# A change to a kernel

A Trainium2 kernel in raw Bass. Each change is traced through the code before it is run; then its result is given, and at the end why.

## The inputs

From the reference program:

~~~python
kernel_name = 'mk_cond_seq_d2_seqx_r8_a44a9b'
~~~

The reference program's inputs, by name, type and shape:

~~~text
x: float32 [16, 128, 128]
cond_1024: float32 [16, 128]
mask_BxS_bk1: bool [16, 128]
L0_cond_norm1_w: float32 [128]
L0_cond_film1_w: float32 [128, 256]
L0_cond_film1_b: float32 [256]
L0_cond_q_w: float32 [128, 128]
L0_cond_q_b: float32 [128]
L0_cond_k_w: float32 [128, 128]
L0_cond_k_b: float32 [128]
L0_cond_v_w: float32 [128, 128]
L0_cond_v_b: float32 [128]
L0_cond_proj_w: float32 [128, 128]
L0_cond_proj_b: float32 [128]
L0_cond_norm2_w: float32 [128]
L0_cond_film2_w: float32 [128, 256]
L0_cond_film2_b: float32 [256]
L0_cond_mlp_w1: float32 [128, 512]
L0_cond_mlp_b1: float32 [512]
L0_cond_mlp_w2: float32 [512, 128]
L0_cond_mlp_b2: float32 [128]
L1_cond_qkv_w: float32 [384, 128]
L1_cond_qkv_b: float32 [384]
L1_cond_proj_w: float32 [128, 128]
L1_cond_proj_b: float32 [128]
L1_cond_fc1_w: float32 [512, 128]
L1_cond_fc1_b: float32 [512]
L1_cond_fc2_w: float32 [128, 512]
L1_cond_fc2_b: float32 [128]
L1_cond_ada_w: float32 [768, 128]
L1_cond_ada_b: float32 [768]
~~~

## The kernel

This version passes the check below. Parts that the changes do not touch are left out, as marked.

~~~python
from contextlib import ExitStack
import concourse.bass as bass
from concourse import mybir
F32 = mybir.dt.float32
F32R = mybir.dt.float32r
BF16 = mybir.dt.bfloat16
I32 = mybir.dt.int32
ALU = mybir.AluOpType
ACT = mybir.ActivationFunctionType
AX = mybir.AxisListType
B, N, C = 16, 128, 128
H, HD = 16, 8
F = 4 * C
FC = F // C
# ... lines 15 to 23 stand in the diff
W_AT, _n = {}, 0
for _name, _size in _W:
    W_AT[_name] = _n
# ... lines 27 to 34 left out
def build(nc, x, weights, rows, mask, gates, out):
    with ExitStack() as ctx:
        def sb(name, shape, dt=F32):
            return ctx.enter_context(nc.sbuf_tensor(name, shape, dt))
        def sem(name):
            return ctx.enter_context(nc.semaphore(name))
        W = sb("W", [128, W_ALL])
        R = sb("R", [128, R_ALL])
        xs = sb("xs", [N, B, C])
        xb = sb("xb", [N, B, C])
        agg = sb("agg", [N, G, 2])
        mean = sb("mean", [N, 2, B])
        rstd = sb("rstd", [N, 4, B])
# ... lines 48 to 55 stand in the diff
        hT = [sb(f"hT{u}", [C, G, N]) for u in range(2)]
        scale = sb("scale", [C, 4, B])
        shift = sb("shift", [C, 4, B])
# ... lines 59 to 67 left out
        hid = [sb(f"hid{u}", [128, FC, G, N]) for u in range(2)]
# ... lines 69 to 84 left out
        xc = [sb(f"xc{u}", [N, C]) for u in range(4)]
        hc = [sb(f"hc{u}", [C, G, N]) for u in range(2)]
        q_sb, k_sb = pT0
        q_pad = sb("q_pad", [128, 4, B, N])
        k_pad = sb("k_pad", [128, 4, B, N])
        vx = [sb(f"vx{u}", [N, G, 8 * 64]) for u in range(2)]
        nm = [sb(f"nm{u}", [N, 16]) for u in range(2)]
        nmT = [sb(f"nmT{u}", [16, N]) for u in range(2)]
        pT = [shared[:, 4 * u:4 * u + 4] for u in range(2)]
        oT = [sb(f"oT{u}", [128, 2, N]) for u in range(2)]
        rden = [sb(f"rden{u}", [N, 16]) for u in range(2)]
        on = [sb(f"on{u}", [N, 16, HD]) for u in range(2)]
        onT = [sb(f"onT{u}", [C, N]) for u in range(2)]
        attn = [sb(f"attn{u}", [N, C]) for u in range(2)]
        gated = [sb(f"gated{u}", [N, C]) for u in range(2)]
        ps = ctx.enter_context(nc.psum_tensor("ps", [128, 8, 512], F32))
        def bank(i):
            return ps[:, i, :].rearrange("p (g n) -> p g n", g=G)
        def w(name, size=C, at=0):
            a = W_AT[name] + at
            return W[:, a:a + size]
# ... lines 106 to 108 left out
        def col(name, j):
            return w(name, 1, j)
        COL = {"q_b": 0, "k_b": 1, "v_b": 2, "n1": 3, "n2": 4, "film1": 5, "film2": 7, "mlp_b1": 9}
        COL1 = {"ada": 0, "v_b": 6, "fc1": 7, "q_b": 11, "k_b": 12}
        names = """x_in0 x_in1 x_in2 x_in3 w_film w_attn0 w_ada w_mlp0 w_block1 rows_in mask_in mask_rin gate_out gate_in y_out
            ident_ok half_ok spare_ok stats_ok film_mm film_one film_ok silu_e silu_one silu_ok
            ada_mm ada_ok gate_ok  wvp_mm wvp_ok bias_ok bcol_ok pbias_ok pad_zero aug_ok aug_out aug_in maskb_ok c_vinit
            a_pow a_xn a_xb a_T a_h a_Q a_K a_V a_qT a_kT a_v a_S a_max a_exp a_PT a_pT a_PV a_rden a_res
# ... lines 117 to 128 stand in the diff
        @block.sync
        def _(sp):
            sp.dma_start(xs[:, 0:G], x[:, 0:G]).then_inc(s["x_in0"], 16)
            for n, (a, b) in enumerate((("q", "x_end"), ("ada", "q1"), ("mlp1", "m_end"), ("q1", None))):
                a, b = W_AT[a], W_AT[b] if b else W_ALL
                sp.dma_start(W[:, a:b], weights[:, a:b]).then_inc(s[("w_attn0", "w_ada", "w_mlp0", "w_block1")[n]], 16)
# ... lines 135 to 141 left out
            for k, (to, at) in enumerate(((q_pad, MASK_ROW), (k_pad, MASK_ROW), (k_pad, MAX_ROW))):
                sp.dma_start(to[at:128:TILE].rearrange("r t b n -> r t (b n)"),
                             aug_rows[k].rearrange("b n -> (b n)").partition_broadcast(4).unsqueeze(1)
                             .broadcast_to((4, 4, B * N))).then_inc(s["aug_in"], 16)
            sp.wait_ge(s["gate_ok"], 1)
            sp.dma_start(gates, gate_rows[:].rearrange("b g c -> b (g c)")).then_inc(s["gate_out"], 16)
            sp.wait_ge(s["gate_out"], 16)
# ... lines 149 to 157 stand in the diff
            def spread_k(g):
                sp.wait_ge(s["c_k"], g + 1)
                spread(k_pad, k_sb, g, "c_ks")
            def shift(b):
                sp.wait_ge(s["c_nm"], b + 1)
                sp.dma_start(q_pad[MAX_ROW:128:TILE, :, b], nmT[b % 2][:]).then_inc(s["c_nms" + "01"[b % 2]], 16)
# ... lines 164 to 174 stand in the diff
            sp.wait_ge(s["y_out"], 5 * 16)
        @block.tensor
        def _(pe):
            mm = nc.tensor.matmul
            def transposes(dst, src, signal):
                for j in range(G):
                    ins = nc.tensor.transpose(dst[:, j], src[:, j], ident[:])
# ... lines 182 to 194 left out
            def a_scores(g):
# ... lines 196 to 198 left out
                for j in range(G):
                    ins = mm(bank(4 + 3 * u)[:, j], qT[u][:, j], kT[u][:, j], start=True, stop=True, skip_group_check=True)
# ... lines 201 to 205 left out
            def a_weighted(g):
# ... lines 207 to 209 left out
                for j in range(G):
                    ins = mm(bank(6)[:, j], pT0[g % 2][:, j], v0[g % 2][:, j], start=True, stop=True, skip_group_check=True)
                ins.then_inc(s["a_PV"], 1)
            def m_norm(p, g, t_bank):
                pe.wait_ge(s[p + "xn"], g + 1)
# ... lines 215 to 242 stand in the diff
            def project_k(g):
                mm(ps[:, K_BANK[g], :], w("k1"), hc[g % 2][:], start=True, stop=True).then_inc(s["c_K"], 1)
            def project_v(g):
                for j in range(G):
# ... lines 247 to 354 stand in the diff
                         start=(j == 0), stop=True, skip_group_check=True)
            ins.then_inc(s["film_mm"], 1)
# ... lines 357 to 359 left out
            mm(ps[:, 6, 0:C], w("vt"), w("proj"), start=True, stop=True).then_inc(s["wvp_mm"], 1)
# ... lines 361 to 367 left out
            for g in range(3):
# ... lines 369 to 376 left out
                if g == 2:
                    m_norm("b_", 0, 4)
# ... lines 379 to 385 stand in the diff
            pe.wait_ge(s["w_ada"], 16)
            pe.wait_ge(s["silu_ok"], 1)
            for n, j in enumerate((1, 4, 0, 3)):
                ins = mm(ps[:, 7, B * n:B * n + B], w("ada", C, C * j), silu[:], start=(n == 0), stop=True,
                         skip_group_check=True)
            for n, j in enumerate((2, 5)):
                mm(ps[0:B, 7, C * n + C:C * n + 2 * C], silu[:], w("ada", C, C * j), start=False, stop=True,
                   skip_group_check=True)
            pe.wait_ge(s["w_block1"], 16)
# ... lines 395 to 445 stand in the diff
            act.dma_start(W[:, 0:W_AT["q"]], weights[:, 0:W_AT["q"]]).then_inc(s["w_film"], 16)
            act.dma_start(R[:, :], rows.partition_broadcast(128)).then_inc(s["rows_in"], 16)
# ... lines 448 to 450 left out
            a(cond_e[:], w("cond", B), ACT.Exp, scale=-1.0).then_inc(s["silu_e"], 1)
            def affine(p, g, k, src):
                act.wait_ge(s[p + "T"], g + 1)
                for j in range(G):
                    b = G * g + j
                    ins = a(hT[g % 2][:, j], src[:, j], ACT.Identity, bias=shift[:, k, b:b + 1],
                            scale=scale[:, k, b:b + 1])
                ins.then_inc(s[p + "h"], 1)
# ... lines 459 to 476 left out
            for g in range(1, 4):
                a_kv(g)
                if g < 3:
                    affine("a_", g + 1, 0, bank(0))
# ... lines 481 to 507 stand in the diff
                v = ps[:, V_BANK[g], :].rearrange("n (a k d) -> n a k d", k=2, d=HD)
                slots = vx[g % 2][:].rearrange("n b (a z) -> n (b a) z", z=64)
# ... lines 510 to 584 stand in the diff
            v.memset(half[:], -0.5).then_inc(s["half_ok"], 1)
            v.memset(spare[:], 0.0).then_inc(s["spare_ok"], 1)
            v.memset(q_pad[:].rearrange("p t b n -> p (t b n)"), 0.0).then_inc(s["pad_zero"], 1)
            def statistics(k, g):
# ... lines 589 to 604 left out
                else:
                    v.tensor_copy(mean[:, 0, G * g:G * g + G], agg[:, :, 0]).then_inc(ok, 1)
                    v.tensor_scalar(ve, agg[:, :, 1], EPS, None, ALU.add).then_inc(ok, 1)
            def d_norm(g):
                dve.wait_ge(s["d_pow"], g + 1)
                if g > 1:
# ... lines 611 to 617 stand in the diff
            statistics(0, 0)
            dve.wait_ge(s["film_mm"], 1)
            for k, c in enumerate(("film1", "film2")):
                v.tensor_scalar(scale[:, k, :], ps[:, 7, 2 * B * k:2 * B * k + B], col("cols0", COL[c]), 1.0,
                                ALU.add, ALU.add).then_inc(s["film_one"], 1)
                v.tensor_scalar(shift[:, k, :], ps[:, 7, 2 * B * k + B:2 * B * k + 2 * B],
# ... lines 624 to 626 left out
                v.tensor_scalar(scale[:, k, :], scale[:, k, :], col("cols0", COL[n]), None, ALU.mult)\
# ... lines 628 to 637 left out
                v.tensor_scalar(qT[g % 2][:], bank(1), col("cols0", COL["q_b"]), C ** -0.5, ALU.add, ALU.mult)\
# ... lines 639 to 681 left out
            def b_residual(g):
                b = G * g
                dve.wait_ge(s["b_M2"], g + 1)
                dve.wait_ge(s["b_xb"], g + 1)
                v.tensor_tensor(xs[:, b:b + G], bank(5), xb[:, b:b + G], ALU.add).then_inc(s["b_res"], 1)
                dve.wait_ge(s["b_res"], g + 1)
            def d_residual(g, j, n):
# ... lines 689 to 695 stand in the diff
                v.tensor_tensor(xs[:, b:b + n], gmul[g % 2][:, rows], xb[:, b:b + n], ALU.add).then_inc(s["d_res"], 1)
            dve.wait_ge(s["ada_mm"], 1)
            for n, j in enumerate((1, 4, 0, 3)):
                dst = scale[:, 2 + n, :] if n < 2 else shift[:, n, :]
                ins = v.tensor_scalar(dst, ps[:, 7, B * n:B * n + B], col("cols1", COL1["ada"] + j),
                                      1.0 if n < 2 else 0.0, ALU.add, ALU.add)
            ins.then_inc(s["ada_ok"], 1)
            v.tensor_tensor(gate_rows[:].rearrange("b g c -> b (g c)"), ps[0:B, 7, C:3 * C], row("gate_b", 2 * C)[0:B, :],
                            ALU.add).then_inc(s["gate_ok"], 1)
            v.tensor_tensor(pbias1[:], ps[:, 7, 3 * C:4 * C], row("proj1_b"), ALU.add).then_inc(s["pbias_ok"], 1)
            b_residual(0)
            statistics(2, 0)
            def front_q(g):
# ... lines 709 to 728 stand in the diff
                v.tensor_tensor(on[b % 2][:], o[:, :, 0:HD], rden[b % 2][:].unsqueeze(2).broadcast_to((N, 16, HD)), ALU.mult)\
# ... lines 730 to 771 stand in the diff
            d_residual(3, 0, 2)
            d_residual(3, 2, 2)
        @block.gpsimd
        def _(pool):
# ... lines 776 to 778 left out
            p.affine_select(out=ident[:], in_=ident[:], compare_op=ALU.not_equal, fill=1.0, base=0,
                            pattern=[[-1, 128]], channel_multiplier=1).then_inc(s["ident_ok"], 1)
            p.memset(aug[:, 2, :], 1.0).then_inc(s["aug_ok"], 1)
            p.memset(k_pad[:].rearrange("p t b n -> p (t b n)"), 0.0).then_inc(s["pad_zero"], 1)
            def root(k, g, signal):
# ... lines 784 to 790 stand in the diff
            def bias_add(g, bias, signal):
                b = G * g
                p.tensor_tensor(xb[:, b:b + G], xs[:, b:b + G], bias.unsqueeze(1).broadcast_to((N, G, C)), ALU.add)\
                    .then_inc(signal, 1)
            def norm(k, g, p_):
# ... lines 796 to 801 left out
                for j in range(G):
                    b = G * g + j
                    ins = p.tensor_scalar(xn[g % 2][:, j], xs[:, b], rstd[:, k, b:b + 1], 0.0, ALU.mult, ALU.add)
# ... lines 805 to 808 left out
            p.tensor_scalar(bcol[:], ident[:], 0.0, col("cols0", COL["v_b"]), ALU.mult, ALU.add).then_inc(s["bcol_ok"], 1)
# ... lines 810 to 832 left out
            p.tensor_scalar(bcol1[:], ident[:], 0.0, col("cols1", COL1["v_b"]), ALU.mult, ALU.add).then_inc(s["bcol_ok"], 1)
# ... lines 834 to 845 left out
            def front_x(b):
                pool.wait_ge(s["c_pow"], b // G + 1)
                if b > 3:
                    pool.wait_ge(s["c_Tx"], b - 3)
                p.tensor_scalar(xc[b % 4][:], xs[:, b], mean[:, 0, b:b + 1], rstd[:, 2, b:b + 1], ALU.subtract, ALU.mult)\
                    .then_inc(s["c_xc"], 1)
            def prepare(b):
                p.tensor_tensor(gtmp[:, b % 2], gate[:, b, 0, :], pbias1[:], ALU.mult).then_inc(s["c_gp"], 1)
                pool.wait_ge(s["c_gp"], b + 1)
                p.tensor_tensor(xb[:, b], xs[:, b], gtmp[:, b % 2], ALU.add).then_inc(s["c_xb"], 1)
            def residual(b):
                pool.wait_ge(s["c_at"], b + 1)
                p.tensor_tensor(gated[b % 2][:], attn[b % 2][:], gate[:, b, 0, :], ALU.mult).then_inc(s["c_ga"], 1)
                pool.wait_ge(s["c_ga"], b + 1)
                pool.wait_ge(s["c_xb"], b + 1)
                p.tensor_tensor(xs[:, b], gated[b % 2][:], xb[:, b], ALU.add).then_inc(s["c_res"], 1)
            for b in range(LEAD + 1):
                if b % G == 0:
                    root(2, b // G, s["c_pow"])
# ... lines 865 to 882 stand in the diff
                p.tensor_tensor(gtmp[:], gate[:, b:b + G, 1, :], row("fc2_b").unsqueeze(1).broadcast_to((N, G, C)),
                                ALU.mult).then_inc(s["d_gp"], 1)
# ... lines 885 to 893 stand in the diff
    import concourse.bacc as bacc
    from concourse.bass_utils import run_bass_kernel_spmd
# ... lines 896 to 930 left out
~~~

## The check

Each version is built for the chip and then run in the instruction-level simulator with its race detector on. The run must end, and the outputs must be finite and agree with the reference within bounds. A version can fail by a data race, a semaphore race, a deadlock, NaN or inf, wrong values, a read of memory that it has not written, or a refusal by the build. The simulator fills memory that was never written with NaN and refuses most reads of bytes that still belong to an earlier tile.

## Change 1, to the kernel above

~~~diff
--- before.py
+++ after.py
@@ -15,9 +15,13 @@
 G = 4
 EPS = 1e-6
 MASKED = -1e9
-MASK_ROW, MAX_ROW = HD, HD + 1
-TILE = 32
+MASK_ROW, MAX_ROW = 1, 2
+TILE, STEP = 32, 4
 LEAD = 7
+S_BANK = (0, 1, 0, 4)
+T_BANK = (2, 5, 2, 3)
+UP_BANK = (0, 2, 3, 1, 4)
+DOWN_BANK = (5, 7)
 _W = [("cond", B), ("film1", 2 * C), ("film2", 2 * C), ("cols0", 16), ("q", C), ("k", C), ("vt", C),
       ("proj", C), ("x_end", 0), ("mlp1", F), ("mlp2", F), ("m_end", 0), ("ada", 6 * C),
       ("cols1", 16), ("q1", C), ("k1", C), ("v1", C), ("proj1", C), ("fc1", F), ("fc2", F)]
@@ -48,8 +52,8 @@
         var_eps = sb("var_eps", [N, 4, B])
         mean_sq = sb("mean_sq", [N, G])
         bn = sb("bn", [N, G, 6])
-        bn_c = sb("bn_c", [N, 6])
-        agg_c = sb("agg_c", [N, 2])
+        bn_c = sb("bn_c", [N, 2, 6])
+        stat = sb("stat", [N, B, 2])
         half = sb("half", [N, B])
         ident = sb("ident", [128, 128])
         xn = [sb(f"xn{u}", [N, G, C]) for u in range(2)]
@@ -117,12 +121,11 @@
             b_pow b_xn b_xb b_T b_h b_M1 b_gelu b_M2 b_res
             c_pow c_xb c_gp c_xc c_Tx c_h c_Q c_K c_V c_q c_k c_v c_qs c_ks
             c_S c_max c_NT c_nm c_nms0 c_nms1 c_T c_exp c_PV c_oT c_T2 c_rden c_on c_T3 c_onT c_pr c_at c_ga c_res c_st
-            d_pow d_xn d_xb d_T d_h d_M1 d_gelu d_M2 d_gm d_gp d_res""".split()
+            d_var d_pow d_xn d_xb d_T d_h d_M1 d_gelu d_M2 d_gm d_gp d_res""".split()
         s = {n: sem(n) for n in names}
         PER_GROUP = 2 * G + 2
         def stats_end(k, g):
             return PER_GROUP * (G * k + g + 1)
-        UP = (2, 3, 0, 1)
         K_BANK = (7, 6, 6, 6)
         V_BANK = (4, 6, 6, 6)
         block = ctx.enter_context(nc.Block())
@@ -149,9 +152,7 @@
             sp.wait_ge(s["maskb_ok"], 1)
             sp.dma_start(gate[:], gates.rearrange("b f -> (b f)").partition_broadcast(128)).then_inc(s["gate_in"], 16)
             def spread(to, of, g, signal):
-                for r in range(4):
-                    sp.dma_start(to[TILE * r:TILE * r + HD, :, G * g:G * g + G], of[TILE * r:TILE * r + TILE])\
-                        .then_inc(s[signal], 16)
+                sp.dma_start(to[0:128:STEP, :, G * g:G * g + G], of[:]).then_inc(s[signal], 16)
             def spread_q(g):
                 sp.wait_ge(s["c_q"], g + 1)
                 spread(q_pad, q_sb, g, "c_qs")
@@ -164,11 +165,11 @@
             spread_q(0)
             spread_k(0)
             for b in range(B):
+                if b % G == 0 and b // G + 1 < B // G:
+                    spread_q(b // G + 1)
+                if b % G == 1 and b // G + 1 < B // G:
+                    spread_k(b // G + 1)
                 shift(b)
-                if b + G < B and b % G == 0:
-                    spread_q(b // G + 1)
-                if b + G < B and b % G == 1:
-                    spread_k(b // G + 1)
             for n, (b, size) in enumerate(((0, G), (G, G), (2 * G, G), (3 * G, 2), (3 * G + 2, 2))):
                 sp.wait_ge(s["d_res"], n + 1)
                 sp.dma_start(out[:, b:b + size], xs[:, b:b + size]).then_inc(s["y_out"], 16)
@@ -215,28 +216,46 @@
                 if g:
                     pe.wait_ge(s[p + "h"], g)
                 transposes(bank(t_bank), xn[g % 2], s[p + "T"])
-            def m_up(p, g, w1, h_bank, chunks=range(FC), some=slice(None)):
-                for f in chunks[some]:
-                    if f == chunks[0]:
-                        pe.wait_ge(s[p + "h"], g + 1)
+            def b_up(g):
+                for f in range(FC):
+                    if f == 0:
+                        pe.wait_ge(s["b_h"], g + 1)
                     if g:
-                        pe.wait_ge(s[p + "gelu"], FC * (g - 1) + chunks.index(f) + 1)
-                    mm(ps[:, h_bank + f, :], w(w1, C, C * f), hT[g % 2][:], start=True, stop=True).then_inc(s[p + "M1"], 1)
-            def m_down(p, g, w2, o_bank, js=range(G)):
-                pe.wait_ge(s[p + "gelu"], FC * (g + 1))
-                if p == "b_" and g:
+                        pe.wait_ge(s["b_gelu"], FC * (g - 1) + f + 1)
+                    mm(ps[:, f, :], w("mlp1", C, C * f), hT[g % 2][:], start=True, stop=True).then_inc(s["b_M1"], 1)
+            def b_down(g):
+                pe.wait_ge(s["b_gelu"], FC * (g + 1))
+                if g:
                     pe.wait_ge(s["b_res"], g)
-                if p == "d_" and g > 1:
+                for j in range(G):
+                    for f in range(FC):
+                        ins = mm(bank(5)[:, j], hid[g % 2][:, f, j], w("mlp2", C, C * f),
+                                 start=(f == 0), stop=(f == FC - 1), skip_group_check=True)
+                ins.then_inc(s["b_M2"], 1)
+            def d_up(g, f):
+                n = FC * g + f
+                pe.wait_ge(s["d_h"], g + 1)
+                if n >= len(UP_BANK):
+                    pe.wait_ge(s["d_gelu"], n - len(UP_BANK) + 1)
+                mm(ps[:, UP_BANK[n % len(UP_BANK)], :], w("fc1", C, C * f), hT[g % 2][:], start=True, stop=True)\
+                    .then_inc(s["d_M1"], 1)
+            def d_down(g, o_bank, js=range(G)):
+                pe.wait_ge(s["d_gelu"], FC * (g + 1))
+                if g > 1:
                     pe.wait_ge(s["d_gm"], g - 1)
                 for j in js:
                     for f in range(FC):
-                        ins = mm(bank(o_bank)[:, j], hid[g % 2][:, f, j], w(w2, C, C * f),
+                        ins = mm(bank(o_bank)[:, j], hid[g % 2][:, f, j], w("fc2", C, C * f),
                                  start=(f == 0), stop=(f == FC - 1), skip_group_check=True)
-                    if j == G - 1 or (p == "d_" and j == G // 2 - 1):
-                        ins.then_inc(s[p + "M2"], 1)
+                    if j % 2:
+                        ins.then_inc(s["d_M2"], 1)
             def turn_x(b):
                 pe.wait_ge(s["c_xc"], b + 1)
-                nc.tensor.transpose(ps[:, 6, N * (b % G):N * (b % G) + N], xc[b % 4][:], ident[:]).then_inc(s["c_Tx"], 1)
+                if b < LEAD + 1:
+                    dst = ps[:, 6, N * (b % G):N * (b % G) + N]
+                else:
+                    dst = ps[:, 7, 2 * N:3 * N]
+                nc.tensor.transpose(dst, xc[b % 4][:], ident[:]).then_inc(s["c_Tx"], 1)
             def project_q(g):
                 pe.wait_ge(s["c_h"], G * (g + 1))
                 mm(ps[:, 6, :], w("q1"), hc[g % 2][:], start=True, stop=True).then_inc(s["c_Q"], 1)
@@ -247,108 +266,113 @@
                     ins = mm(bank(V_BANK[g])[:, j], hc[g % 2][:, j], w("v1"), start=True, stop=True,
                              skip_group_check=True)
                 ins.then_inc(s["c_V"], 1)
-            def scores(b):
-                if b % G == 0:
-                    pe.wait_ge(s["c_qs"], 64 * (b // G + 1))
-                    pe.wait_ge(s["c_ks"], 64 * (b // G + 1))
-                if b:
-                    pe.wait_ge(s["c_max"], 2 * b)
-                if b > 1:
-                    pe.wait_ge(s["c_exp"], 2 * (b - 2) + 1)
+            def score(b, r, t, to):
+                some = slice(TILE * r, TILE * r + TILE)
+                return mm(bank(to)[:, t], q_pad[some, t, b], k_pad[some, t, b], start=True, stop=True, skip_group_check=True)
+            def score_t(b, r, t, to):
+                some = slice(TILE * r, TILE * r + TILE)
+                return mm(bank(to)[:, t], k_pad[some, t, b], q_pad[some, t, b], start=True, stop=True, skip_group_check=True)
+            def whole_scores(b):
                 for t in range(4):
                     for r in range(4):
-                        some = slice(TILE * r, TILE * r + TILE)
-                        ins = mm(bank(r)[:, t], q_pad[some, t, b], k_pad[some, t, b], start=True, stop=True,
-                                 skip_group_check=True)
-                ins.then_inc(s["c_S"], 1)
-            def scores_t(b):
-                pe.wait_ge(s["c_nms" + "01"[b % 2]], 16 * (b // 2 + 1))
-                if b + 1 < B:
-                    pe.wait_ge(s["c_max"], 2 * (b + 1) + 1)
-                else:
-                    pe.wait_ge(s["c_exp"], 2 * (b - 1) + 1)
-                if b == 0:
-                    pe.wait_ge(s["b_res"], 4)
-                    pe.wait_ge(s["c_v"], 1)
-                else:
-                    pe.wait_ge(s["c_oT"], b)
+                        ins = score(b, r, t, r)
+                        if t == 3 and r % 2:
+                            ins.then_inc(s["c_S"], 1)
+            def whole_scores_t(b, banks):
                 for t in range(4):
                     for r in range(4):
-                        some = slice(TILE * r, TILE * r + TILE)
-                        ins = mm(bank((0, 1, 4, 5)[r])[:, t], k_pad[some, t, b], q_pad[some, t, b], start=True, stop=True,
-                                 skip_group_check=True)
-                ins.then_inc(s["c_T"], 1)
+                        ins = score_t(b, r, t, banks[r])
+                        if t == 3 and r > 1:
+                            ins.then_inc(s["c_T"], 1)
+            def slot(b, e):
+                r, q = 2 * e, 2 - 2 * e
+                for t in range(4):
+                    score(b, r, t, S_BANK[r])
+                    score_t(b - 2, q, t, T_BANK[q])
+                    one = score(b, r + 1, t, S_BANK[r + 1])
+                    two = score_t(b - 2, q + 1, t, T_BANK[q + 1])
+                one.then_inc(s["c_S"], 1)
+                two.then_inc(s["c_T"], 1)
+            def shifted(b):
+                pe.wait_ge(s["c_nms" + "01"[b % 2]], 16 * (b // 2 + 1))
+            def first_slot(b):
+                if b % G == 0:
+                    pe.wait_ge(s["c_qs"], 16 * (b // G + 1))
+                    pe.wait_ge(s["c_ks"], 16 * (b // G + 1))
+                shifted(b - 2)
+                pe.wait_ge(s["c_max"], 4 * (b - 1) + (4 if b == 2 else 3))
+                if b > 2:
+                    pe.wait_ge(s["c_exp"], 4 * (b - 3) + 3)
+                if b > 3:
+                    pe.wait_ge(s["c_oT"], 2 * (b - 3))
+                slot(b, 0)
+            def second_slot(b):
+                if b == 2:
+                    pe.wait_ge(s["c_v"], 1)
+                    pe.wait_ge(s["b_res"], 4)
+                pe.wait_ge(s["c_max"], 4 * b + 1)
+                pe.wait_ge(s["c_exp"], 4 * (b - 2) + 1)
+                slot(b, 1)
             def turn_maxima(b):
-                pe.wait_ge(s["c_max"], 2 * b + 2)
-                nc.tensor.transpose(ps[0:16, 7, 3 * N:4 * N], nm[b % 2][:], ident[:]).then_inc(s["c_NT"], 1)
-            def weighted(b):
-                pe.wait_ge(s["c_exp"], 2 * b + 2)
-                pe.wait_ge(s["c_v"], b // G + 1)
+                pe.wait_ge(s["c_max"], 4 * b + 4)
+                nc.tensor.transpose(ps[0:16, 6, 3 * N:4 * N], nm[b % 2][:], ident[:]).then_inc(s["c_NT"], 1)
+            def weighted(b, e, to, at=0):
                 v = vx[b // G % 2][:, b % G].rearrange("n (e j s c) -> n e j s c", e=2, j=4, s=2)
                 p = pT[b % 2].rearrange("n (e s) j q -> n e j s q", e=2)
-                for e in range(2):
-                    for s2 in range(2):
-                        for j in range(4):
-                            ins = mm(ps[32 * j:32 * j + 32, 5, N * e:N * e + N], v[:, e, j, s2], p[:, e, j, s2],
-                                     start=(s2 == 0), stop=(s2 == 1), skip_group_check=True)
+                for s2 in range(2):
+                    for j in range(4):
+                        ins = mm(ps[32 * j:32 * j + 32, to, at:at + N], v[:, e, j, s2], p[:, e, j, s2],
+                                 start=(s2 == 0), stop=(s2 == 1), skip_group_check=True)
                 ins.then_inc(s["c_PV"], 1)
             def back_a(b):
-                pe.wait_ge(s["c_oT"], b + 1)
+                pe.wait_ge(s["c_oT"], 2 * b + 2)
                 if b:
-                    pe.wait_ge(s["c_at"], b - 1 if b < B - 2 else b)
-                    pe.wait_ge(s["c_onT"], b)
+                    pe.wait_ge(s["c_on"], b)
                 for e in range(2):
-                    ins = nc.tensor.transpose(ps[:, 7, 128 * e:128 * e + 128], oT[b % 2][:, e], ident[:])
+                    ins = nc.tensor.transpose(ps[:, 6, 128 * e:128 * e + 128], oT[b % 2][:, e], ident[:])
                 ins.then_inc(s["c_T2"], 1)
             def back_b(b):
                 pe.wait_ge(s["c_on"], b + 1)
-                nc.tensor.transpose(ps[:, 7, 2 * N:3 * N], on[b % 2][:].rearrange("n h d -> n (h d)"), ident[:]).then_inc(s["c_T3"], 1)
+                if b:
+                    pe.wait_ge(s["c_at"], b)
+                nc.tensor.transpose(ps[:, 7, N:2 * N], on[b % 2][:].rearrange("n h d -> n (h d)"), ident[:]).then_inc(s["c_T3"], 1)
             def back_c(b):
                 pe.wait_ge(s["c_onT"], b + 1)
-                pe.wait_ge(s["c_nm"], min(b + 4, B))
-                mm(ps[:, 7, 3 * N:3 * N + C], onT[b % 2][:], w("proj1"), start=True, stop=True).then_inc(s["c_pr"], 1)
-            def step(b):
-                if b < B:
-                    scores(b)
-                if b >= B:
-                    back_b(b - 3)
-                    if b == B:
-                        back_c(B - 4)
-                if 0 <= b - 2 < B:
-                    weighted(b - 2)
-                if 0 <= b - 3 < B - 3:
-                    back_b(b - 3)
-                if b and b + LEAD < B:
-                    if b % G == 1:
-                        pe.wait_ge(s["c_q"], b // G + 2)
-                    elif b % G == 2:
-                        pe.wait_ge(s["c_k"], b // G + 2)
-                    elif b % G == 3:
-                        pe.wait_ge(s["c_v"], b // G + 2)
+                mm(ps[:, 7, 0:C], onT[b % 2][:], w("proj1"), start=True, stop=True).then_inc(s["c_pr"], 1)
+            def between(b):
+                g = b - 1
+                if g % G < 3 and g // G + 1 < B // G:
+                    pe.wait_ge(s[("c_q", "c_k", "c_v")[g % G]], g // G + 2)
+                if b in (13, 15):
+                    pe.wait_ge(s["d_h"], (b - 11) // 2)
+                if b >= 4:
+                    back_a(b - 4)
+                turn_maxima(b - 1)
+                if b >= 5:
+                    pe.wait_ge(s["c_onT"], b - 4)
+                if b + LEAD < B:
+                    pe.wait_ge(s["c_h"], b + LEAD)
                     turn_x(b + LEAD)
-                if 0 <= b - 4 < B - 4:
-                    back_c(b - 4)
-                if b >= B:
-                    back_c(b - 3)
-                if b == B:
-                    m_up("d_", 0, "fc1", 0, UP, slice(0, 2))
-                if 0 <= b - 1 < B:
-                    scores_t(b - 1)
-                if 0 <= b - 2 < B:
-                    back_a(b - 2)
-                if b < B:
-                    turn_maxima(b)
-                if b % G < 3 and b // G + 1 < B // G:
-                    g = b // G + 1
-                    pe.wait_ge(s["c_h"], min(b + LEAD + 1, B))
-                    if b % G == 0:
-                        project_q(g)
-                    elif b % G == 1:
-                        pe.wait_ge(s["c_q"], g + 1)
-                        project_k(g)
-                    else:
-                        pe.wait_ge(s["c_k"], g + 1)
-                        project_v(g)
+                if b >= 5:
+                    back_c(b - 5)
+            def behind(b):
+                pe.wait_ge(s["c_max"], 4 * b + 2)
+                pe.wait_ge(s["c_exp"], 4 * (b - 2) + 2)
+                if b >= 3:
+                    pe.wait_ge(s["c_v"], (b - 3) // G + 1)
+                    weighted(b - 3, 0, 1)
+                    weighted(b - 3, 1, 3)
+                if b + LEAD < B:
+                    pe.wait_ge(s["c_h"], b + LEAD + 1)
+                if b >= 4:
+                    back_b(b - 4)
+                project(b)
+            def project(b):
+                g = b // G + 1
+                if g < B // G and b % G < 3:
+                    if b:
+                        pe.wait_ge(s["c_nm"], b)
+                    (project_q, project_k, project_v)[b % G](g)
             pe.wait_ge(s["w_film"], 16)
             for j in range(4):
                 ins = mm(ps[:, 7, B * j:B * j + B], w(("film1", "film2")[j // 2], C, C * (j % 2)), w("cond", B),
@@ -379,7 +403,7 @@
                 a_scores(g + 1)
                 a_weighted(g)
             pe.wait_ge(s["w_mlp0"], 16)
-            m_up("b_", 0, "mlp1", 0)
+            b_up(0)
             a_turn(3)
             m_norm("b_", 1, 4)
             a_weighted(3)
@@ -395,51 +419,105 @@
             pe.wait_ge(s["bcol_ok"], 2)
             mm(ps[:, 7, 3 * C:4 * C], bcol1[:], w("proj1"), start=False, stop=True, skip_group_check=True)\
                 .then_inc(s["ada_mm"], 1)
-            m_down("b_", 0, "mlp2", 5)
-            m_up("b_", 1, "mlp1", 0)
+            b_down(0)
+            b_up(1)
             m_norm("b_", 2, 4)
-            m_up("b_", 2, "mlp1", 0)
+            b_up(2)
             m_norm("b_", 3, 4)
             pe.wait_ge(s["a_res"], B)
             for b in range(G):
                 turn_x(b)
-            m_down("b_", 1, "mlp2", 5)
+            b_down(1)
             project_q(0)
             pe.wait_ge(s["pbias_ok"], 1)
             project_k(0)
-            m_up("b_", 3, "mlp1", 0)
+            b_up(3)
             project_v(0)
-            m_down("b_", 2, "mlp2", 5)
+            b_down(2)
             pe.wait_ge(s["c_q"], 1)
             for b in range(G, 2 * G):
                 turn_x(b)
-            m_down("b_", 3, "mlp2", 5)
-            pe.wait_ge(s["c_vinit"], 4)
             pe.wait_ge(s["aug_in"], 3 * 16)
             pe.wait_ge(s["b_gelu"], FC * 4)
-            for b in range(B):
-                step(b)
+            pe.wait_ge(s["c_qs"], 16)
+            pe.wait_ge(s["c_ks"], 16)
+            whole_scores(0)
+            b_down(3)
+            pe.wait_ge(s["c_vinit"], 4)
+            pe.wait_ge(s["c_k"], 1)
+            pe.wait_ge(s["c_h"], 2 * G)
+            turn_maxima(0)
+            whole_scores(1)
+            pe.wait_ge(s["c_nm"], 1)
+            project_q(1)
+            turn_x(LEAD + 1)
+            pe.wait_ge(s["c_q"], 2)
+            project(1)
+            for b in range(2, B):
+                first_slot(b)
+                between(b)
+                second_slot(b)
+                behind(b)
+                if b in (12, 14):
+                    pe.wait_ge(s["c_nm"], b)
+                    pe.wait_ge(s["c_on"], b - 3)
+                    m_norm("d_", (b - 12) // 2, 6)
+            shifted(B - 2)
+            pe.wait_ge(s["c_max"], 4 * B)
+            pe.wait_ge(s["c_exp"], 4 * (B - 2))
+            pe.wait_ge(s["c_oT"], 2 * (B - 3))
+            whole_scores_t(B - 2, (0, 5, 2, 3))
+            back_a(B - 4)
+            turn_maxima(B - 1)
+            back_c(B - 5)
             pe.wait_ge(s["c_v"], B // G)
-            m_norm("d_", 0, 6)
-            pe.wait_ge(s["c_max"], 2 * B)
-            step(B)
-            m_norm("d_", 1, 6)
-            pe.wait_ge(s["c_exp"], 2 * B - 1)
-            m_up("d_", 0, "fc1", 0, UP, slice(2, 4))
-            step(B + 1)
-            m_up("d_", 1, "fc1", 0, UP, slice(0, 2))
-            step(B + 2)
-            m_up("d_", 1, "fc1", 0, UP, slice(2, 4))
+            weighted(B - 3, 0, 1)
+            weighted(B - 3, 1, 4)
+            back_b(B - 4)
+            pe.wait_ge(s["c_exp"], 4 * (B - 2) + 3)
+            d_up(0, 0)
+            shifted(B - 1)
+            pe.wait_ge(s["c_oT"], 2 * (B - 2))
+            whole_scores_t(B - 1, (1, 4, 2, 3))
+            back_a(B - 3)
+            back_c(B - 4)
+            pe.wait_ge(s["c_exp"], 4 * (B - 1))
+            weighted(B - 2, 0, 5)
+            weighted(B - 2, 1, 5, N)
+            back_b(B - 3)
+            pe.wait_ge(s["c_exp"], 4 * (B - 1) + 1)
+            d_up(0, 1)
+            pe.wait_ge(s["c_exp"], 4 * (B - 1) + 2)
+            d_up(0, 2)
+            pe.wait_ge(s["c_exp"], 4 * B)
+            pe.wait_ge(s["c_oT"], 2 * (B - 1))
+            weighted(B - 1, 0, 5)
+            weighted(B - 1, 1, 5, N)
+            d_up(0, 3)
+            back_a(B - 2)
+            back_c(B - 3)
+            back_b(B - 2)
+            d_up(1, 0)
+            back_a(B - 1)
+            back_c(B - 2)
+            d_up(1, 1)
+            back_b(B - 1)
+            d_up(1, 2)
+            d_up(1, 3)
+            back_c(B - 1)
+            d_down(0, 5)
             m_norm("d_", 2, 6)
+            for f in range(FC):
+                d_up(2, f)
+            m_norm("d_", 3, 6)
             pe.wait_ge(s["c_at"], B)
-            m_down("d_", 0, "fc2", 7)
-            m_up("d_", 2, "fc1", 0, UP)
-            m_norm("d_", 3, 6)
-            m_down("d_", 1, "fc2", 5)
-            m_up("d_", 3, "fc1", 0, UP)
-            m_down("d_", 2, "fc2", 7)
-            m_down("d_", 3, "fc2", 5, range(2))
-            m_down("d_", 3, "fc2", 6, range(2, 4))
+            d_down(1, 7)
+            for f in range(FC):
+                d_up(3, f)
+            d_down(2, 5)
+            d_down(3, 7, range(2))
+            pe.wait_ge(s["d_h"], 4)
+            d_down(3, 6, range(2, 4))
         @block.scalar
         def _(act):
             a = nc.scalar.activation
@@ -481,27 +559,28 @@
                 else:
                     affine("b_", 0, 1, bank(4))
                 a_exp(g)
-            def gelus(p, g, func, bcols, bat, h_bank, chunks=range(FC), some=slice(None)):
-                for f in chunks[some]:
-                    act.wait_ge(s[p + "M1"], FC * g + chunks.index(f) + 1)
+            def b_gelus(g):
+                for f in range(FC):
+                    act.wait_ge(s["b_M1"], FC * g + f + 1)
                     if g > 1:
-                        act.wait_ge(s[p + "M2"], (g - 1) * (2 if p == "d_" else 1))
-                    a(hid[g % 2][:, f], bank(h_bank + f), func, bias=col(bcols, bat + f)).then_inc(s[p + "gelu"], 1)
-            gelus("b_", 0, ACT.Gelu, "cols0", COL["mlp_b1"], 0)
+                        act.wait_ge(s["b_M2"], g - 1)
+                    a(hid[g % 2][:, f], bank(f), ACT.Gelu, bias=col("cols0", COL["mlp_b1"] + f)).then_inc(s["b_gelu"], 1)
+            b_gelus(0)
             affine("b_", 1, 1, bank(4))
-            gelus("b_", 1, ACT.Gelu, "cols0", COL["mlp_b1"], 0)
+            b_gelus(1)
             affine("b_", 2, 1, bank(4))
-            gelus("b_", 2, ACT.Gelu, "cols0", COL["mlp_b1"], 0)
+            b_gelus(2)
             affine("b_", 3, 1, bank(4))
             def front_h(b):
                 act.wait_ge(s["c_Tx"], {0: G, G: LEAD + 1}.get(b, b + 1))
                 act.wait_ge(s["ada_ok"], 1)
-                a(hc[b // G % 2][:, b % G], bank(6)[:, b % G], ACT.Identity, bias=shift[:, 2, b:b + 1],
+                src = ps[:, 6, N * (b % G):N * (b % G) + N] if b < LEAD + 1 else ps[:, 7, 2 * N:3 * N]
+                a(hc[b // G % 2][:, b % G], src, ACT.Identity, bias=shift[:, 2, b:b + 1],
                   scale=scale[:, 2, b:b + 1]).then_inc(s["c_h"], 1)
             def front_k(g):
                 act.wait_ge(s["c_K"], g + 1)
                 if g:
-                    act.wait_ge(s["c_ks"], 64 * g)
+                    act.wait_ge(s["c_ks"], 16 * g)
                 a(k_sb[:], bank(K_BANK[g]), ACT.Identity, bias=col("cols1", COL1["k_b"])).then_inc(s["c_k"], 1)
             def front_v(g):
                 act.wait_ge(s["c_V"], g + 1)
@@ -510,75 +589,96 @@
                 for k in range(2):
                     ins = a(slots[:, :, 48 * k:48 * k + HD], v[:, :, k], ACT.Copy)
                 ins.then_inc(s["c_v"], 1)
-            def weights_of(b, e):
-                act.wait_ge(s["c_T"], b + 1)
-                a(pT[b % 2][:, 2 * e:2 * e + 2], ps[:, 4 * e:4 * e + 2, :].rearrange("n r (t q) -> n r t q", t=4),
-                  ACT.Exp, scale=HD ** -0.5).then_inc(s["c_exp"], 1)
+            def weights_of(b, r, of):
+                act.wait_ge(s["c_T"], 2 * b + (1 if b < B - 2 and r > 1 or r == 2 else 2))
+                a(pT[b % 2][:, r], bank(of), ACT.Exp, scale=HD ** -0.5).then_inc(s["c_exp"], 1)
             def turned_o(b):
                 act.wait_ge(s["c_T3"], b + 1)
                 if b:
                     act.wait_ge(s["c_pr"], b)
-                a(onT[b % 2][:], ps[:, 7, 2 * N:3 * N], ACT.Copy).then_inc(s["c_onT"], 1)
-            def back_o(b):
-                act.wait_ge(s["c_PV"], b + 1)
-                a(oT[b % 2][:], ps[:, 5, 0:2 * N].rearrange("p (e n) -> p e n", e=2), ACT.Copy).then_inc(s["c_oT"], 1)
+                a(onT[b % 2][:], ps[:, 7, N:2 * N], ACT.Copy).then_inc(s["c_onT"], 1)
+            def back_o(b, e, of, at=0):
+                act.wait_ge(s["c_PV"], 2 * b + (e + 1 if b < B - 2 else 2))
+                a(oT[b % 2][:, e], ps[:, of, at:at + N], ACT.Copy).then_inc(s["c_oT"], 1)
             def projected(b):
                 act.wait_ge(s["c_pr"], b + 1)
                 if b > 1:
                     act.wait_ge(s["c_ga"], b - 1)
-                a(attn[b % 2][:], ps[:, 7, 3 * N:3 * N + C], ACT.Copy).then_inc(s["c_at"], 1)
+                a(attn[b % 2][:], ps[:, 7, 0:C], ACT.Copy).then_inc(s["c_at"], 1)
             def step(b):
-                if 0 <= b - 2 < B - 1:
-                    weights_of(b - 2, 1)
-                if b % G == 2 and b // G + 1 < B // G:
+                if b >= 2:
+                    weights_of(b - 2, 2, T_BANK[2])
+                    weights_of(b - 2, 3, T_BANK[3])
+                if b >= 5:
+                    projected(b - 5)
+                if 0 < b and b + LEAD < B:
+                    front_h(b + LEAD)
+                if b >= 2:
+                    weights_of(b - 2, 0, T_BANK[0])
+                    weights_of(b - 2, 1, T_BANK[1])
+                if b >= 3:
+                    back_o(b - 3, 0, 1)
+                    back_o(b - 3, 1, 3)
+                if b >= 4:
+                    turned_o(b - 4)
+                if b % G == 1 and b // G + 1 < B // G:
                     front_k(b // G + 1)
-                elif b % G == 3 and b // G + 1 < B // G:
+                elif b % G == 2 and b // G + 1 < B // G:
                     front_v(b // G + 1)
-                if b == B:
-                    projected(B - 4)
-                if b >= B:
-                    turned_o(b - 3)
-                if 0 <= b - 2 < B:
-                    back_o(b - 2)
-                if 0 <= b - 3 < B - 3:
-                    turned_o(b - 3)
-                if 0 <= b - 4 < B - 4:
-                    projected(b - 4)
-                if b and b + LEAD < B:
-                    front_h(b + LEAD)
-                if b >= B:
-                    projected(b - 3)
-                if 0 <= b - 1 < B:
-                    weights_of(b - 1, 0)
-            gelu = ACT.Gelu_apprx_tanh
-            def d_gelus(g, some=slice(None)):
-                gelus("d_", g, gelu, "cols1", COL1["fc1"], 0, UP, some)
+            def d_gelu(g, f):
+                n = FC * g + f
+                act.wait_ge(s["d_M1"], n + 1)
+                if g > 1:
+                    act.wait_ge(s["d_M2"], (g - 1) * 2)
+                a(hid[g % 2][:, f], bank(UP_BANK[n % len(UP_BANK)]), ACT.Gelu_apprx_tanh, bias=col("cols1", COL1["fc1"] + f))\
+                    .then_inc(s["d_gelu"], 1)
             for b in range(G):
                 front_h(b)
             front_k(0)
-            gelus("b_", 3, ACT.Gelu, "cols0", COL["mlp_b1"], 0)
+            b_gelus(3)
             act.wait_ge(s["c_vinit"], 2)
             front_v(0)
             for b in range(G, 2 * G):
                 front_h(b)
             act.wait_ge(s["spare_ok"], 1)
             a(spare[:], spare[:], ACT.Exp)
-            for b in range(B):
+            for b in range(1, B):
                 step(b)
-            affine("d_", 0, 3, bank(6))
-            step(B)
-            weights_of(B - 1, 1)
-            affine("d_", 1, 3, bank(6))
-            d_gelus(0, slice(0, 1))
-            step(B + 1)
-            d_gelus(0, slice(1, 2))
-            step(B + 2)
-            d_gelus(0, slice(2, 4))
-            d_gelus(1)
-            affine("d_", 2, 3, bank(6))
-            d_gelus(2)
-            affine("d_", 3, 3, bank(6))
-            d_gelus(3)
+                if b in (12, 14):
+                    affine("d_", (b - 12) // 2, 3, bank(6))
+            weights_of(B - 2, 2, 2)
+            weights_of(B - 2, 3, 3)
+            weights_of(B - 2, 0, 0)
+            weights_of(B - 2, 1, 5)
+            projected(B - 5)
+            back_o(B - 3, 0, 1)
+            back_o(B - 3, 1, 4)
+            turned_o(B - 4)
+            weights_of(B - 1, 2, 2)
+            weights_of(B - 1, 3, 3)
+            weights_of(B - 1, 0, 1)
+            weights_of(B - 1, 1, 4)
+            projected(B - 4)
+            back_o(B - 2, 0, 5)
+            back_o(B - 2, 1, 5, N)
+            turned_o(B - 3)
+            d_gelu(0, 0)
+            back_o(B - 1, 0, 5)
+            back_o(B - 1, 1, 5, N)
+            projected(B - 3)
+            d_gelu(0, 1)
+            turned_o(B - 2)
+            d_gelu(0, 2)
+            projected(B - 2)
+            d_gelu(0, 3)
+            turned_o(B - 1)
+            projected(B - 1)
+            for f in range(FC):
+                d_gelu(1, f)
+            for g in (2, 3):
+                affine("d_", g, 3, bank(6))
+                for f in range(FC):
+                    d_gelu(g, f)
         @block.vector
         def _(dve):
             v = nc.vector
@@ -611,7 +711,7 @@
                     dve.wait_ge(s["d_T"], g - 1)
                 for j in range(G):
                     b = G * g + j
-                    ins = v.tensor_scalar(xn[g % 2][:, j], xs[:, b], mean[:, 1, b:b + 1], rstd[:, 3, b:b + 1],
+                    ins = v.tensor_scalar(xn[g % 2][:, j], xs[:, b], stat[:, b, 0:1], rstd[:, 3, b:b + 1],
                                           ALU.subtract, ALU.mult)
                 ins.then_inc(s["d_xn"], 1)
             dve.wait_ge(s["x_in0"], 16)
@@ -689,7 +789,7 @@
                 b = G * g + j
                 dve.wait_ge(s["d_M2"], 2 * g + (j + n) // 2)
                 rows = slice(j, j + n)
-                o = bank(6 if n < G and j else (7, 5)[g % 2])[:, rows]
+                o = bank(6 if n < G and j else DOWN_BANK[g % 2])[:, rows]
                 v.tensor_tensor(gmul[g % 2][:, rows], o, gate[:, b:b + n, 1, :], ALU.mult).then_inc(s["d_gm"], 1)
                 dve.wait_ge(s["d_gm"], g + 1 + j // 2)
                 dve.wait_ge(s["d_xb"], g + 1)
@@ -709,20 +809,17 @@
                 dve.wait_ge(s["c_Q"], g + 1)
                 dve.wait_ge(s["maskb_ok"], 1)
                 if g:
-                    dve.wait_ge(s["c_qs"], 64 * g)
+                    dve.wait_ge(s["c_qs"], 16 * g)
                 v.scalar_tensor_tensor(out=q_sb[:], in0=bank(6), scalar=col("cols1", COL1["q_b"]),
                                        in1=mask_b[:, G * g:G * g + G], op0=ALU.add, op1=ALU.mult).then_inc(s["c_q"], 1)
-            def maxima(b):
-                dve.wait_ge(s["c_S"], b + 1)
-                for e in range(2):
-                    v.tensor_reduce(nm[b % 2][:, 8 * e:8 * e + 8],
-                                    ps[:, 2 * e:2 * e + 2, :].rearrange("n r (t k) -> n (r t) k", t=4), AX.X, ALU.max,
-                                    negate=True).then_inc(s["c_max"], 1)
+            def maximum(b, r, of):
+                dve.wait_ge(s["c_S"], 2 * b + 1 + r // 2)
+                v.tensor_reduce(nm[b % 2][:, 4 * r:4 * r + 4], bank(of), AX.X, ALU.max, negate=True).then_inc(s["c_max"], 1)
             def turned_max(b):
                 dve.wait_ge(s["c_NT"], b + 1)
-                v.tensor_copy(nmT[b % 2][:], ps[0:16, 7, 3 * N:4 * N]).then_inc(s["c_nm"], 1)
+                v.tensor_copy(nmT[b % 2][:], ps[0:16, 6, 3 * N:4 * N]).then_inc(s["c_nm"], 1)
             def normalise(b):
-                o = ps[:, 7, 0:256].rearrange("n (h z) -> n h z", z=16)
+                o = ps[:, 6, 0:256].rearrange("n (h z) -> n h z", z=16)
                 dve.wait_ge(s["c_T2"], b + 1)
                 v.reciprocal(rden[b % 2][:], o[:, :, HD]).then_inc(s["c_rden"], 1)
                 dve.wait_ge(s["c_rden"], b + 1)
@@ -730,42 +827,49 @@
                     .then_inc(s["c_on"], 1)
             def next_statistics(b):
                 dve.wait_ge(s["c_res"], b + 1)
-                v.bn_stats(bn_c[:], xs[:, b]).then_inc(s["c_st"], 1)
-                dve.wait_ge(s["c_st"], 4 * b + 1)
-                v.bn_aggr(agg_c[:], bn_c[:]).then_inc(s["c_st"], 1)
-                dve.wait_ge(s["c_st"], 4 * b + 2)
-                v.tensor_scalar(var_eps[:, 3, b:b + 1], agg_c[:, 1:2], EPS, None, ALU.add).then_inc(s["c_st"], 1)
-                v.tensor_copy(mean[:, 1, b:b + 1], agg_c[:, 0:1]).then_inc(s["c_st"], 1)
+                v.bn_stats(bn_c[:, b % 2], xs[:, b]).then_inc(s["c_st"], 1)
+                dve.wait_ge(s["c_st"], 2 * b + 1)
+                v.bn_aggr(stat[:, b], bn_c[:, b % 2]).then_inc(s["c_st"], 1)
             def step(b):
-                if b < B:
-                    maxima(b)
-                    turned_max(b)
-                if 0 <= b - 2 < B:
-                    normalise(b - 2)
+                maximum(b, 0, S_BANK[0])
+                turned_max(b - 1)
+                maximum(b, 1, S_BANK[1])
+                if b >= 4:
+                    normalise(b - 4)
+                maximum(b, 2, S_BANK[2])
+                maximum(b, 3, S_BANK[3])
                 if b % G == 0 and b // G + 1 < B // G:
                     front_q(b // G + 1)
-                if 0 <= b - 5 < B and b < B:
+                if b >= 5:
                     next_statistics(b - 5)
-                if b >= B:
-                    if b == B:
-                        next_statistics(B - 5)
-                    next_statistics(b - 4)
             b_residual(1)
             front_q(0)
             statistics(2, 1)
             b_residual(2)
             statistics(2, 2)
+            for r in range(4):
+                maximum(0, r, r)
+            turned_max(0)
             b_residual(3)
+            for r in range(4):
+                maximum(1, r, r)
+            front_q(1)
             statistics(2, 3)
-            for b in range(B - 1):
+            for b in range(2, B):
                 step(b)
-            d_norm(0)
-            step(B - 1)
-            d_norm(1)
-            for b in range(B, B + 4):
-                step(b)
-                if b == B + 1:
-                    d_norm(2)
+                if b in (11, 13):
+                    d_norm((b - 11) // 2)
+            turned_max(B - 1)
+            normalise(B - 4)
+            next_statistics(B - 5)
+            normalise(B - 3)
+            next_statistics(B - 4)
+            d_norm(2)
+            normalise(B - 2)
+            next_statistics(B - 3)
+            normalise(B - 1)
+            next_statistics(B - 2)
+            next_statistics(B - 1)
             d_norm(3)
             for g in range(3):
                 d_residual(g, 0, G)
@@ -784,7 +888,10 @@
                 if k < 3:
                     pool.wait_ge(s["stats_ok"], stats_end(k, g))
                 else:
-                    pool.wait_ge(s["c_st"], 4 * G * (g + 1))
+                    pool.wait_ge(s["c_st"], 2 * G * (g + 1))
+                    p.tensor_scalar(var_eps[:, k, G * g:G * g + G], stat[:, G * g:G * g + G, 1], 1.0, EPS, ALU.mult, ALU.add)\
+                        .then_inc(s["d_var"], 1)
+                    pool.wait_ge(s["d_var"], g + 1)
                 pool.wait_ge(s["half_ok"], 1)
                 p.tensor_tensor(rstd[:, k, G * g:G * g + G], var_eps[:, k, G * g:G * g + G], half[:, 0:G], ALU.pow)\
                     .then_inc(signal, 1)
@@ -865,18 +972,6 @@
                 front_x(b)
             pool.wait_ge(s["gate_in"], 16)
             pool.wait_ge(s["pbias_ok"], 1)
-            for b in range(B + 3):
-                if b + LEAD + 1 < B:
-                    if (b + LEAD + 1) % G == 0:
-                        root(2, (b + LEAD + 1) // G, s["c_pow"])
-                    front_x(b + LEAD + 1)
-                if b < B:
-                    prepare(b)
-                for k in (b - 4,) if b < B else (B - 4, B - 3) if b == B else (b - 3,):
-                    if k >= 0:
-                        residual(k)
-                        if k % G == 0 and k:
-                            root(3, k // G - 1, s["d_pow"])
             def d_bias(g):
                 b = G * g
                 pool.wait_ge(s["c_res"], b + G)
@@ -885,9 +980,29 @@
                 pool.wait_ge(s["d_gp"], g + 1)
                 p.tensor_tensor(xb[:, b:b + G], xs[:, b:b + G], gtmp[:], ALU.add).then_inc(s["d_xb"], 1)
                 pool.wait_ge(s["d_xb"], g + 1)
-            d_bias(0)
+            for b in range(B):
+                if b + LEAD + 1 < B:
+                    if (b + LEAD + 1) % G == 0:
+                        root(2, (b + LEAD + 1) // G, s["c_pow"])
+                    front_x(b + LEAD + 1)
+                prepare(b)
+                if b >= 5:
+                    residual(b - 5)
+                if b in (9, 13):
+                    root(3, (b - 9) // G, s["d_pow"])
+                if b == 11:
+                    pool.wait_ge(s["c_xb"], b + 1)
+                    d_bias(0)
+            pool.wait_ge(s["c_xb"], B)
+            residual(B - 5)
+            d_bias(1)
+            residual(B - 4)
+            root(3, 2, s["d_pow"])
+            residual(B - 3)
+            residual(B - 2)
+            residual(B - 1)
             root(3, 3, s["d_pow"])
-            for g in range(1, 4):
+            for g in (2, 3):
                 d_bias(g)
 def kernel(**inputs):
     import numpy as np
~~~

### Trace

1. Inventory.
- Constants: MASK_ROW/MAX_ROW become 1/2, STEP is 4, and bank tables S_BANK, T_BANK, UP_BANK, DOWN_BANK appear. `bn_c` gains a slot; `stat` and semaphore `d_var` are new.
- SP: `spread` is one DMA (+16, was 64), and the spreads move ahead of `shift`.
- PE: `m_up`/`m_down` split. `slot` interleaves score(b) with score_t(b-2). `between`/`behind` place back_a and turn_maxima (bank 6), turn_x, back_b and back_c (bank 7), weighted (banks 1, 3). The tail is written out.
- ACT: exps per row tile, `back_o` per half, d affines inside the loop.
- DVE: `maximum` per tile, statistics to `stat`, d_norm 0 and 1 after steps 11 and 13.
- Pool: variance via `d_var`; `residual(b - 5)`; roots and d_bias(0) inside the loop.

2. Spread layout. `to[0:128:STEP, ...]` is [32,4,G,N] and `of[:]` is [128,G,N]. Source partition 4i+t lands at partition 4i, column t. The old form put channel 32r+4k+t at partition 32r+k; now it is 32r+4k in the same row tile. Spread rows are multiples of 4 and rows 1, 2 mod 32 stay for mask and max. Both operands move alike, so the dot product is kept. The other rows are zeroed through `pad_zero`.

3. DMA counts. c_qs is waited at 16*(b//G+1), and front_q(g) waits 16*g before rewriting q_sb; front_k does the same with c_ks, so one DMA at a time fills each. For c_nms0/1, shift(b+2) needs turn_maxima(b+2) in between(b+3), behind first_slot(b+2), which waits for shift(b). Two in flight never share a count, and nmT is free before its rewrite.

4. Do different row tiles meet in one bank? slot(b,0) writes 0,1 (scores) and 2,3 (transposed); slot(b,1) writes 0,4 and 2,5. Bank 0 passes from tile 0 to tile 2 behind `c_max, 4 * b + 1`; bank 2 from tile 2 to tile 0 behind `c_exp, 4 * (b - 2) + 1`. The Trainium skill's PSUM page makes different row tiles in one bank a collision; these waits separate them.

5. first_slot reuse, b=5. Bank 0: maximum(4,2) is c_max 19 = 4*4+3. Bank 2: exps run 2,3,0,1, so tile 0 of block 2 is c_exp 11 = 4*2+3. Banks 1 and 3 held weighted(1), read by back_o(1), and `c_oT` 4 covers it. At b=2, c_max 8 clears whole_scores(1). At b=3 no weighted has run. Bank 4 at b=2 follows c_v 1, bank 5 follows b_res 4.

6. behind(b) puts weighted(b-3) in banks 1 and 3 after c_max 4b+2 and c_exp 4(b-2)+2, exactly the readers of score tile 1 and T tile 3. pT[b%2] is rewritten only after c_T from slot(b), issued after weighted(b-4).

7. Bank 6, DVE reads against PE writes. back_a(b-4), then turn_maxima(b-1), both write it. Could normalise(b-4) read while turn_maxima writes? DVE's order is maximum(b,0), turned_max(b-1) waiting c_NT b, then normalise, so both writes are done. project(b) waits c_nm b, and for b≥4 back_b(b-4) has waited c_on b-3. The next `between` waits on c_q, c_k or c_v for that projection. Without a projection, back_a waits c_on.

8. Bank 7. After turn_x(b+7) comes back_c(b-5) with no wait on front_h. ACT runs projected(b-5), waiting c_pr, before front_h(b+7), so the read follows the write. back_b waits c_h b+8 and c_at; the next `between` waits c_onT b-4 before turn_x. At b=2,3,4 the c_h b+7 wait guards bank 7.

9. hc and vx. front_v(2) in ACT step 6 rewrites vx[0], last read by weighted(3) in behind(6). project_v(2) is issued after it there and c_V 3 gates the copy. front_h(12) needs turn_x(12) in between(5), after project_v(1) in behind(2).

10. Startup cycle? whole_scores(0) needs c_ks 16, from front_k(0), which ACT runs before b_gelus(3). b_down(3) needs b_res 3, done before DVE's maximum(0,·). turned_max(0) needs turn_maxima(0), after b_down(3). project_q(1) needs c_nm 1, front_q(1) then frees spread_q(1), then shift(0), which first_slot(2) wants. front_k(1) in ACT step 1 needs project(1), issued before first_slot(2). No cycle.

11. Middle trip b=8: front_q(3) on DVE waits project_q(3) in behind(8), whose c_h 16 comes from front_h(15) in ACT step 8. SP's spread_q(3) holds back shift(8), not needed until first_slot(10). Pool's residual(3) needs projected(3) from back_c(3) in between(8). These advance.

12. Early d work. root(3,0) at Pool b=9 waits c_st 8, reached in DVE step 8; root(3,1) at b=13 waits 16, reached in step 12. `stat` is complete first, and `d_var` gates the power. d_norm(0) follows step 11. m_norm(0) writes bank 6 after c_nm 12 and c_on 9, and between(13) waits d_h 1; the second pair is closed by d_h 2 at b=15.

13. d_bias(0) at b=11 overwrites all of gtmp and xb[0:4]: `c_xb, b + 1` and c_res 4 (residual(3), b=8) precede, and its d_xb wait precedes prepare(12). d_bias(1) follows c_xb 16.

14. Tail banks. T(14) uses 0,5,2,3 after c_max 64, c_exp 56, c_oT 26. weighted(13) uses 1,4, both read. d_up(0,0) takes bank 0 after c_exp 59, the third exp of block 14. T(15) takes 1,4 after c_oT 28; 2,3 are covered by 59. weighted(14) takes bank 5 after 60. d_up(0,1), (0,2), (0,3) take 2,3,1 after 61, 62, 64; d_up(1,0) takes 4, also covered. weighted(15) waits c_oT 30.

15. Tail order. d_norm(2) sits before normalise(14); it needs root(3,2), hence residual(12), hence back_c(12), issued before back_a(14). No cycle. back_b(15) waits c_on 16, so m_norm(2) may use bank 6; back_a(15)'s c_oT 32 clears bank 5 for d_down(0).

16. Up and down. Block n≥5 waits d_gelu n-4, the reader of its bank. d_gelu(2,·) needs d_M2 2 from d_down(0), issued before; d_gelu(3,·) needs 4 from d_down(1,7), issued before d_up(3,·). `if j % 2` gives two per group, 8 in all, matching 2g+(j+n)//2. DOWN_BANK (5,7) agrees with calls 5,7,5,7 and the last half in 6 after d_h 4.

17. Operands. `stat[:, b]` is [N,2] for bn_aggr; Pool reads SBUF only. The added space is 144 bytes. Aliases in lines 69 to 84 are not printed and carry no weight.

18. The riskiest access is bank 7 shared by turn_x, back_c, back_b and the ACT reads; ACT's projected-before-front_h order and back_b's c_h wait close it. No open race, cycle or wrong index was found, so the version is expected to pass.

Verdict before the run: it passes the check (chance of passing: 82 in 100).

### Result

The version passed the check. It also gave the right result on a Trainium2 chip.

## Why change 1 passed

A near version failed with a data race:

~~~text
PsumBankConflict: PSUM bank conflict (core 0): PE WRITE(ps) and the earlier Activation READ(ps) both use PSUM bank 7, partitions 0-31, and nothing orders them: the earlier instruction is Activation instruction #114 and engine PE is only synchronized with Activation instructions through #113.
Prior Instruction I-1948 : ACT Activation wait:S[c_T3]>=1 out=[dt.float32@onT0_set:[[128, 128], [1, 128]]] in=[dt.float32@ps_set+3712:[[4096, 128], [1, 128]], 0, 1, 0] func=ActivationFunctionType.Copy  update:S[c_onT]++1
[cut]
~~~

From that version to this one:

~~~diff
--- before.py
+++ after.py
@@ -349,4 +349,6 @@
                     back_a(b - 4)
                 turn_maxima(b - 1)
+                if b >= 5:
+                    pe.wait_ge(s["c_onT"], b - 4)
                 if b + LEAD < B:
                     pe.wait_ge(s["c_h"], b + LEAD)
~~~

The weak place is PSUM bank 7, which `turn_x`, `back_b` and `back_c` write and ACT reads. `back_b(0)` in `behind(4)` writes columns 128 to 255, and `turned_o(0)` reads them. Next, `between(5)` issues `turn_x(12)` into `ps[:, 7, 2 * N:3 * N]`: other columns, same bank. The PSUM page of the Trainium skill makes a bank and quadrant the unit of collision, so disjoint columns do not help.

`pe.wait_ge(s["c_onT"], b - 4)` waits for `c_onT` 1 at b=5, which `turned_o(0)` raises. The near version lacks exactly this wait. Its message names the `onT0` read at `ps_set+3712` (7*512+128), waiting `c_T3` 1, as ACT #114, with PE ordered only through #113. In ACT `step(4)` the instruction just before `turned_o(0)` is `back_o(1, 1, 3)`, which `back_a(1)` covers by `c_oT` 4. `c_h` 12 comes from `front_h(11)`, earlier in that step. The PE side is not named; `turn_x(12)` is likely, being the first bank 7 write after the missing wait.

`back_c` has its own `c_onT` wait, but it stands after `turn_x`. `back_b` waits `c_at`, which closes the preceding `projected` read, and `projected` before `front_h` in ACT order keeps the read of the transpose behind `back_c`'s write.

The trace in hindsight. Step 8 decided it: it walks bank 7 and names the `c_onT` wait before `turn_x`. Its "the next `between` waits c_onT b-4" mixes indices: counted from `behind(b)`, which issues `back_b(b-4)`, the value is b-3 (1 at b=4), so the closure stands.

Step 18 is incomplete where it says "ACT's projected-before-front_h order and back_b's c_h wait close it". Those two lines stand in the near version as well, which raced; the `c_onT` wait is needed too.

Step 7's last sentence, "Without a projection, back_a waits c_on", is false at b=4: `behind(3)` issues no projection, and `back_a(0)` skips its `c_on` wait under `if b:`. There the `turned_max(2)` read of bank 6 is covered by `shifted(2)` in `first_slot(4)`, since `shift(2)` waits `c_nm` 3.

The other recounted steps hold: `c_max` 19 and `c_exp` 11 in step 5, the tail banks in step 14, 144 bytes in step 17. Step 17 leaves the unprinted aliases open; the simulator pass shows no conflict there, and the chip run gave the right result.

To carry over. When a transpose or matmul is moved into a PSUM bank that another engine still reads at other columns, find, for each write to that bank, the wait that covers the last read issued before it. A wait on an earlier instruction of the reading engine, or one placed after the write, does not cover it.
